# A change to a kernel

A Trainium2 kernel in raw Bass. Each change is traced through the code before it is run; then its result is given, and at the end why.

## The inputs

The reference program's inputs, by name, type and shape:

~~~text
x: float32 [128, 32, 512]
itok_B_0_15: int32 [128]
itok_B_3_7: int32 [128]
L0_cond_weights: float32 [16, 32, 32]
L0_ffn_W_base: float32 [512, 512]
L0_ffn_b_base: float32 [512]
L0_ffn_W_gate: float32 [8, 512]
L0_ffn_A: float32 [8, 16, 512]
L0_ffn_B: float32 [8, 512, 16]
L1_cond_A: float32 [8, 512, 16]
L1_cond_B: float32 [8, 16, 512]
L1_ffn_gate_w: float32 [16, 512]
L1_ffn_bias: float32 [16]
L1_ffn_Wg: float32 [16, 256, 512]
L1_ffn_Wu: float32 [16, 256, 512]
L1_ffn_Wd: float32 [16, 512, 256]
L1_ffn_Sg: float32 [256, 512]
L1_ffn_Su: float32 [256, 512]
L1_ffn_Sd: float32 [512, 256]
~~~

## The kernel

This version passes the check below. Parts that the changes do not touch are left out, as marked.

~~~python
from contextlib import ExitStack
import concourse.bass as bass
from concourse import mybir
F32 = mybir.dt.float32
F32R = mybir.dt.float32r
I32 = mybir.dt.int32
U32 = mybir.dt.uint32
ALU = mybir.AluOpType
ACT = mybir.ActivationFunctionType
AX = mybir.AxisListType
P = 128
BATCH, SEQ, D = 128, 32, 512
TOK = BATCH * SEQ
NT = TOK // P
BPT = P // SEQ
KC = D // P
E0, K0, R = 8, 2, 16
E1, K1, I1 = 16, 4, 256
IC = I1 // P
NE = E1 + 1
NA = 8
GU = 2 * I1
REGION = TOK + P
SPARE = E1
NS = TOK * K1 // P + SPARE
ROWS = E1 * REGION + SPARE * P
U = 4
V = 8
ROW = R + 4
A_COL, W_COL, T_COL = R, R + 1, R + 2
AHEAD = 5
def adaln_ffn_kernel(nc, x, cond, adapters, batch_adapters, cond_w, base_w, base_b, gate_lora0, lora_b0, adapter_b,
                     adapter_a, gate1, bias1, gate_up, down, out):
    q_rows = nc.dram_tensor("q_rows", [ROWS, ROW], F32).ap()
    t_rows = nc.dram_tensor("t_rows", [TOK, ROW], F32).ap()
    acc = nc.dram_tensor("acc", [TOK + (1 + U) * P, D], F32).ap()
    xr = x.rearrange("b s d -> (b s) d")
    outr = out.rearrange("b s d -> (b s) d")
    with ExitStack() as ctx:
        def sb(name, shape, dt=F32):
            return ctx.enter_context(nc.sbuf_tensor(name, shape, dt))
        def sem(name):
            return ctx.enter_context(nc.semaphore(name))
        bank = [ctx.enter_context(nc.psum_tensor(f"bank{i}", [P, 512], F32)) for i in range(8)]
# ... lines 45 to 54 left out
        row_t = sb("row_t", [P, V, ROW])
# ... lines 56 to 60 left out
        def sb1(name, shape, dt=F32):
            return first_use.enter_context(nc.sbuf_tensor(name, shape, dt))
        wd_raw = sb1("wd_raw", [P, NE * IC, D])
        stage = [sb1(f"stage{b}", [P, KC, GU])[:, :, :] for b in range(2)]
        with nc.sbuf_tensor("base_w_hi", [P, KC, D], F32R) as base_w_hi:
# ... lines 66 to 76 left out
        cond_row = sb1("cond_row", [P, NT], U32)
# ... lines 78 to 81 left out
        base_w_lo = sb1("base_w_lo", [P, KC, D], F32R)
# ... lines 83 to 100 left out
        yT_hi = sb1("yT_hi", [P, 2, KC, P], F32R)
        yT_lo = sb1("yT_lo", [P, 2, KC, P], F32R)
        hw = sb1("hw", [P, E0, R])
        hwT_hi = sb1("hwT_hi", [P, P], F32R)
        hwT_lo = sb1("hwT_lo", [P, P], F32R)
# ... lines 106 to 113 left out
        exp0 = sb1("exp0", [P, K0])
# ... lines 115 to 118 left out
        exp1 = sb1("exp1", [P, E1])
# ... lines 120 to 126 left out
        mask = sb1("mask", [P, 2, E1], F32R)
        rk = sb1("rk", [P, E1])
        rowno = sb1("rowno", [P, E1])
        iota_s = sb1("iota_s", [1, NS])
        ge = sb1("ge", [1, NS, E1])
        ts = yT[0:1, :, :, :].rearrange("p s c t -> p (s c t)")[:, 0:4 * NS].rearrange("p (a n) -> p a n", a=4)
        first_use.close()
        wd_lo = sb("wd_lo", [P, NE * IC, D], F32R)
        tok_i = sb("tok_i", [P, U], U32)
        qxT = sb("qxT", [P, 2, P])
        sg = sb("sg", [P, 2, I1])
        z = sb("z", [P, 2, I1])
        z_hi = sb("z_hi", [P, 2, IC, P], F32R)
        z_lo = sb("z_lo", [P, 2, IC, P], F32R)
        y_sb = sb("y_sb", [P, U, D])
        m_tile = sb("m_tile", [P, 2, GU])
        behind = 3 * KC * GU - U - 2 * (P + 2 * I1 + 2 * IC * P + GU) - U * D
        sb("behind", [P, behind])
        wd_hi = sb("wd_hi", [P, NE * IC, D], F32R)
        sums = m_all[:, 0:V, :]
        s = {n: sem(n) for n in (
            "made", "consts", "cond_in", "small_in", "cond_row", "gl0_in", "base_w_in", "lb0_in", "ab_in", "aa_in",
            "split_hi", "split_lo", "gate_q_mm", "gate_q_ready", "ci_ready", "bd_ready", "xb_ready",
            "hwT_hi", "yT_mm", "yT_ready", "yT_hi", "yT_lo", "h_mm", "d_ready", "exp0", "r0_step", "hw_ready", "hwT_mm",
            "hwT_lo", "base_mm", "r_mm", "x1_ready", "x1T_mm", "x1T_ready", "q_mm", "qT_ready", "s_mm", "exp1", "r1_step", "w_ready", "mask_ready", "rank_mm", "rank_step",
            "rank_done", "row_step", "rows_ready", "wd_in", "zeros_out",
            "m_mm", "m_ready", "t_step", "pad_ready", "tables", "pads", "spare_out", "wd_hi", "wd_lo",
            "qx_ready", "qx_mm", "qxT_ready", "gu_mm", "silu", "z_ready", "z_hi", "z_lo", "m_tile",
            "y_mm", "y_ready", "tok_ready", "out_ready",
            "dve_held", "pool_held")}
        def ring(name, n):
            return [sem(f"{name}{i}") for i in range(n)]
        x_in, w_in, x1_out, scat, t_out = (ring(n, U) for n in ("x_in", "w_in", "x1_out", "scat", "t_out"))
        st_in = ring("st_in", 3)
        row_in = ring("row_in", V)
        added = ring("added", U)
        a_in = ring("a_in", V)
        o_out = ring("o_out", V)
        Y, X1T, HT, H, R0, R1, Q, QT = bank
        RB = (R0, R1)
        FB = (H, R0, R1)
        EARLY = {NT - 4: 0, NT - 3: 1, NT - 1: 2, NT: 3, NT + 1: 4, NT + 2: 5, NT + 3: 6}
        rank_ps = HT[:, P:P + 2 * E1]
        s_ps, q_ps = QT[:, 0:E1], QT[:, E1:E1 + R]
        b_qx, b_gu, b_y = Y, (X1T, HT), (Q, QT, R0, R1)
        def back(u, p, lag, n):
            d = p - lag
            return u + d // n, d % n
        def live(u, p, n, count):
            return not isinstance(u, int) or 0 <= n * u + p < count
        def late(u, p, n, k):
            return not isinstance(u, int) or n * u + p >= k
        def adds(u, p):
            return 16 * (V // U * u + p // U) + 16
        def passes(eng, n, count, lag, lead, body, most_lead=None, after_lead=None, start=None):
            first = -(-(lag + n) // n)
            last = (count - (lead if most_lead is None else most_lead)) // n
            for i in range(-lead if start is None else start, first * n):
                body(i // n, i % n)
                if i == 0 and after_lead:
                    after_lead()
            with eng.Fori(first, last) as u:
                for p in range(n):
                    body(u, p)
            for i in range(last * n, count + lag):
                body(i // n, i % n)
        def stage_of(e):
            if e < 4:
                return e % 2, 16 * (e // 2) + 16
            b = (e + 1) % 3
            return b, 16 * ((e + 1) // 3) + (0 if b == 2 else 16)
        block = ctx.enter_context(nc.Block())
        @block.sync
        def _(sp):
            def step(u, p):
                t = U * u + p
                if live(u, p, U, NT):
                    if late(u, p, U, U):
                        sp.wait_ge(s["x1_ready"], t - U + 1)
                    sp.dma_start(xt[:, p, :], xr[bass.ts(t, P), :]).then_inc(x_in[p], 16)
                    if isinstance(u, int) and t == 0:
                        sp.dma_start(gl0_sb[:, :, :], gate_lora0).then_inc(s["gl0_in"], 16)
                        sp.wait_ge(s["cond_in"], 16 * BPT)
                        sp.dma_start(stage[1], base_w).then_inc(s["base_w_in"], 16)
                    if isinstance(u, int) and t == 1:
                        sp.dma_start(lb0_sb[:, :], lora_b0).then_inc(s["lb0_in"], 16)
                        sp.dma_start(ab_sb[:, :, :], adapter_b).then_inc(s["ab_in"], 16)
                        sp.dma_start(aa_sb[:, :, :], adapter_a).then_inc(s["aa_in"], 16)
                        sp.dma_start(g1_sb[:, :, :], gate1).then_inc(s["aa_in"], 16)
                        sp.wait_ge(s["made"], 7)
                        sp.dma_start(acc[TOK:TOK + P, :], zero_tile[:, :]).then_inc(s["zeros_out"], 16)
                        sp.wait_ge(s["consts"], 5)
                        for n in range(SPARE):
                            sp.dma_start(q_rows[E1 * REGION + n * P:E1 * REGION + (n + 1) * P, :],
                                         pad_row[:, 1 + n % U, :]).then_inc(s["spare_out"], 16)
                    if isinstance(u, int) and t == U - 1:
                        sp.wait_ge(s["split_lo"], 1)
                        sp.wait_ge(s["split_hi"], 1)
                        for b in range(2):
                            sp.dma_start(stage[b], gate_up[b]).then_inc(st_in[b], 16)
                v, w = back(u, p, 2, U)
                if live(v, w, U, NT):
                    sp.dma_start(wd_raw[:, bass.ds(U * v + w, 1), :], down[:, bass.ds(U * v + w, 1), :])\
                        .then_inc(s["wd_in"], 16)
                v, w = back(u, p, 6, U)
                if live(v, w, U, NT):
                    sp.wait_ge(s["x1_ready"], U * v + w + 1)
                    sp.dma_start(acc[bass.ts(U * v + w, P), :], x1[:, w, :]).then_inc(x1_out[w], 16)
                    sp.wait_ge(s["w_ready"], U * v + w + 1)
                    sp.dma_start(t_rows[bass.ts(U * v + w, P), :], rows[:, w, 0, :]).then_inc(t_out[w], 16)
            passes(sp, U, NT, 6, 0, step)
            for n in range(NT, NE * IC):
                sp.dma_start(wd_raw[:, n, :], down[:, n, :]).then_inc(s["wd_in"], 16)
            with sp.Fori(4, (NE + 1) // 3) as u:
                for b in range(3):
                    sp.wait_ge(s["m_mm"], 3 * u + b - 3)
                    sp.dma_start(stage[b], gate_up[3 * u + b - 1]).then_inc(st_in[b], 16)
            sp.wait_ge(s["tables"], 3)
            sp.wait_ge(s["pads"], 16 * E1)
# ... lines 246 to 249 left out
            def free_row(t, u, p, n):
                if late(u, p, V, V) or n:
                    sp.wait_ge(s["qx_ready"], t - V + 1)
                    sp.wait_ge(s["tok_ready"], t - V + 1)
            def tile_step(u, p):
                t = V * u + p
                free_row(t, u, p, 0)
                row = sp.value_load(tile_row[0:1, bass.ds(t, 1)], min_val=0, max_val=ROWS - P)
                sp.dma_start(row_t[:, p, :], q_rows[bass.ds(row, P), :]).then_inc(row_in[p], 16)
            passes(sp, V, NS, 0, 0, tile_step)
            def load_shared(u, p):
                t = V * u + p
                sp.wait_ge(s["qx_ready"], NS + t - V + 1)
                if isinstance(u, int) and t < V:
                    sp.wait_ge(s["tok_ready"], NS + t - V + 1)
                sp.dma_start(row_t[:, p, :], t_rows[bass.ts(t, P), :]).then_inc(row_in[p], 16)
            def load_sums(u, p):
                sp.dma_start(sums[:, p, :], acc[bass.ts(V * u + p, P), :]).then_inc(a_in[p], 16)
            def store_out(u, p):
                t = V * u + p
                sp.wait_ge(s["out_ready"], t + 1)
                sp.dma_start(outr[bass.ts(t, P), :], sums[:, p, :]).then_inc(o_out[p], 16)
# ... lines 272 to 276 left out
            def last_step(u, p):
                v, w = back(u, p, 1 - V, V)
                if live(v, w, V, NT) and late(u, p, V, 1):
                    load_shared(v, w)
                v, w = back(u, p, -AHEAD, V)
                if live(v, w, V, NT):
                    if late(v, w, V, V):
                        sp.wait_ge(o_out[w], 16 * v)
                    load_sums(v, w)
                v, w = back(u, p, 1, V)
                if live(v, w, V, NT):
                    store_out(v, w)
# ... lines 289 to 292 left out
        def _(pool):
            def fill(dst, **how):
                return pool.iota(dst, allow_small_or_imprecise_dtypes=True, **how)
# ... lines 296 to 300 left out
            pool.memset(zero_tile[:, :], 0.0).then_inc(s["made"], 1)
# ... lines 302 to 316 left out
            def gather_cond(u, p):
                if late(u, p, U, U):
                    pool.wait_ge(s["bd_ready"], U * u + p - U + 1)
                pool.tensor_copy(cidx[:, p:p + 1], cond_row[:, bass.ds(U * u + p, 1)]).then_inc(s["ci_ready"], 1)
                pool.wait_ge(s["ci_ready"], U * u + p + 1)
                pool.sem_inc(s["pool_held"])
                pool.indirect_dma_start(
                    out=wrow[:, p, :], out_offset=None, in_=cond_w,
                    in_offset=bass.IndirectOffsetOnAxis(ap=cidx[:, p:p + 1], axis=0)).then_inc(w_in[p], 16)
# ... lines 326 to 367 left out
            def add_step(u, p):
# ... lines 369 to 371 left out
                for d in range(1, U):
                    v, w = back(u, p, d, V)
                    if late(u, p, V, d):
                        pool.wait_ge(added[w % U], adds(v, w) + new)
                pool.wait_ge(s["tok_ready"], t + 1)
                pool.wait_ge(s["y_ready"], t + 1)
                pool.sem_inc(s["pool_held"])
# ... lines 379 to 383 left out
        def _(act):
            for b in range(BPT):
                act.dma_start(cond_i[b * SEQ:(b + 1) * SEQ, :], cond[b:b + 1, :].broadcast_to([SEQ, NT]))\
                    .then_inc(s["cond_in"], 16)
            act.wait_ge(s["cond_in"], 16 * BPT)
            for b in range(BPT):
                act.dma_start(adapter_i[b * SEQ:(b + 1) * SEQ, :], adapters[b:b + 1, :].broadcast_to([SEQ, NT]))\
                    .then_inc(s["small_in"], 16)
            act.dma_start(base_b_sb[:, :], base_b.rearrange("(a d) -> a d", a=1).broadcast_to([P, D]))\
                .then_inc(s["small_in"], 16)
            act.dma_start(bias_sb[:, :], bias1.rearrange("(a d) -> a d", a=1).broadcast_to([P, E1]))\
                .then_inc(s["small_in"], 16)
            act.dma_start(batch_i[:, :], batch_adapters.rearrange("(a d) -> a d", a=1).broadcast_to([P, BATCH]))\
                .then_inc(s["small_in"], 16)
            act.wait_ge(s["base_w_in"], 16)
            act.copy(base_w_hi[:, :, :], stage[1]).then_inc(s["split_hi"], 1)
            def load_stage(e):
                b = stage_of(e)[0]
                act.dma_start(stage[b], gate_up[e]).then_inc(st_in[b], 16)
            def fold(e):
                act.wait_ge(s["m_mm"], e + 1)
                act.copy(m_all[:, e, :], (H if e < 3 else FB[e % 3])[:, :]).then_inc(s["m_ready"], 1)
            def step(u, p):
                i = U * u + p if isinstance(u, int) else None
                if i == NT:
                    act.wait_ge(s["base_mm"], NT)
                    load_stage(4)
                if i is not None and i > NT:
# ... lines 412 to 414 left out
                if live(v, w, U, NT):
                    t = U * v + w
                    act.wait_ge(s["hwT_mm"], t + 1)
                    if late(v, w, U, 1):
                        act.wait_ge(s["r_mm"], t)
                    act.copy(hwT_hi[:, :], HT[:, 0:P]).then_inc(s["hwT_hi"], 1)
                if live(u, p, U, NT):
                    act.wait_ge(s["d_ready"], U * u + p + 1)
                    act.activation(exp0[:, :], d0[:, :], ACT.Exp, accum_out=sum0[:, 0:1]).then_inc(s["exp0"], 1)
                v, w = back(u, p, -1, U)
                if live(v, w, U, NT):
                    t = U * v + w
                    act.wait_ge(s["yT_mm"], t + 1)
                    if late(v, w, U, 2):
                        act.wait_ge(s["base_mm"], t - 1)
                    act.copy(yT[:, w % 2, :, :].rearrange("p c t -> p (c t)"), Y[:, :]).then_inc(s["yT_ready"], 1)
                    act.copy(yT_hi[:, w % 2, :, :].rearrange("p c t -> p (c t)"), Y[:, :]).then_inc(s["yT_hi"], 1)
                v, w = back(u, p, 2, U)
                if live(v, w, U, NT):
                    t = U * v + w
                    act.wait_ge(s["x1T_mm"], t + 1)
                    if late(v, w, U, 1):
                        act.wait_ge(s["q_mm"], t)
                    act.copy(x1T[:, :, :].rearrange("p c t -> p (c t)"), X1T[:, :]).then_inc(s["x1T_ready"], 1)
                if i in EARLY and i < NT:
                    fold(EARLY[i])
                    load_stage((2, 3, 5)[EARLY[i]])
                v, w = back(u, p, 3, U)
                if live(v, w, U, NT):
                    t = U * v + w
                    act.wait_ge(s["s_mm"], t + 1)
                    if late(v, w, U, 1):
                        act.wait_ge(s["mask_ready"], t)
                    act.activation(exp1[:, :], s_ps, ACT.Exp, scale=-1.0).then_inc(s["exp1"], 1)
                    if late(v, w, U, U):
                        act.wait_ge(scat[w], 16 * K1 * v)
# ... lines 451 to 456 left out
            def first_gate():
                act.wait_ge(s["gate_q_mm"], 1)
                act.copy(gate_q[:, 0:E1], Q[:, 0:E1]).then_inc(s["gate_q_ready"], 1)
            passes(act, U, NT, 3, 1, step, after_lead=first_gate)
            def high(e):
                act.copy(wd_hi[:, bass.ds(2 * e, 2), :], wd_raw[:, bass.ds(2 * e, 2), :]).then_inc(s["wd_hi"], 1)
            for e in (5, 6, 7):
                fold(e)
                load_stage(e + 3)
            act.wait_ge(s["wd_in"], 16 * NE * IC)
            act.wait_ge(s["pad_ready"], 1)
            act.wait_ge(s["t_step"], 12)
            act.wait_ge(s["zeros_out"], 16)
            for p in range(U):
                act.wait_ge(added[p], 16)
            act.wait_ge(s["row_step"], NT)
            act.wait_ge(s["rows_ready"], NT)
            for p in range(U):
                act.wait_ge(scat[p], 16 * K1 * (NT // U))
                act.wait_ge(x1_out[p], 16 * (NT // U))
                act.wait_ge(t_out[p], 16 * (NT // U))
            for e in range(8, NE):
                fold(e)
                if e == 11:
                    act.wait_ge(s["tables"], 3)
                for n in range(3 * (e - 8), min(3 * (e - 8) + 3, NE)):
                    high(n)
            def silu(t, i, p):
                act.wait_ge(s["gu_mm"], t + 1)
                if i is None or i >= 2:
                    act.wait_ge(s["z_ready"], t - 1)
                act.activation(sg[:, p % 2, :], b_gu[p % 2][:, 0:I1], ACT.Silu).then_inc(s["silu"], 1)
            def z_high(t, i, p):
                act.wait_ge(s["z_ready"], t + 1)
                if i is None or i >= 2:
                    act.wait_ge(s["y_mm"], t - 1)
                act.copy(z_hi[:, p % 2, :, :].rearrange("p c t -> p (c t)"), z[:, p % 2, :]).then_inc(s["z_hi"], 1)
            def turned(t, i, p):
                act.wait_ge(s["qx_mm"], t + 1)
                if i is None or i >= 2:
                    act.wait_ge(s["gu_mm"], t - 1)
                act.copy(qxT[:, p % 2, :], b_qx[:, 0:P]).then_inc(s["qxT_ready"], 1)
            def index(u, p):
                return V * u + p if isinstance(u, int) else None
            def tile_step(u, p):
                t = V * u + p
                if live(u, p, V, NS):
                    silu(t, index(u, p), p)
                v, w = back(u, p, 1, V)
                if live(v, w, V, NS):
                    z_high(V * v + w, index(v, w), w)
                v, w = back(u, p, -1, V)
                if live(v, w, V, NS):
                    turned(V * v + w, index(v, w), w)
                v, w = back(u, p, 2, V)
                if live(v, w, V, NS):
                    act.wait_ge(s["y_mm"], V * v + w + 1)
                    if late(v, w, V, U):
                        act.wait_ge(added[w % U], adds(v, w))
                    act.activation(y_sb[:, w % U, :], b_y[w % U][:, :], ACT.Copy, scale=row_t[:, w, W_COL:W_COL + 1])\
                        .then_inc(s["y_ready"], 1)
            def last_step(u, p):
                t = NS + V * u + p
                if live(u, p, V, NT):
                    silu(t, None, p)
                v, w = back(u, p, 1, V)
                if live(v, w, V, NT):
                    z_high(NS + V * v + w, None, w)
                v, w = back(u, p, -1, V)
                if live(v, w, V, NT):
                    turned(NS + V * v + w, None, w)
            def step(u, p):
                tile_step(u, p)
                i = V * u + p - NS if isinstance(u, int) else -V
                if i >= -1:
                    last_step(i // V, i % V)
# ... lines 533 to 535 left out
        def _(pe):
            def mm(o, lhsT, rhs, start, stop):
                return pe.matmul(o, lhsT, rhs, start=start, stop=stop)
            def mm_split(o, left, right, start, stop):
                mm(o, left[0], right[0], start, False)
                mm(o, left[1], right[0], False, False)
                return mm(o, left[0], right[1], False, stop)
            def fold(e, bank, b, loaded):
                pe.wait_ge(st_in[b], loaded)
                for c in range(KC):
                    last = mm(bank[:, :], aa_sb[:, c, :], stage[b][:, c, :], c == 0, c == KC - 1)
                last.then_inc(s["m_mm"], 1)
            def step(u, p):
# ... lines 549 to 559 left out
                if live(u, p, U, NT):
# ... lines 561 to 566 left out
                    if i is not None and i - 1 in EARLY:
                        pe.wait_ge(s["m_ready"], EARLY[i - 1] + 1)
                    for c in range(KC):
                        last = mm(H[:, 0:E0 + E0 * R], yT[:, p % 2, c, :], gl0_sb[:, c, :], c == 0, c == KC - 1)
                    last.then_inc(s["h_mm"], 1)
                v, w = back(u, p, -1, U)
                if live(v, w, U, NT):
# ... lines 574 to 576 left out
                    if late(v, w, U, 1):
                        pe.wait_ge(s["yT_lo"], t)
                    for c in range(KC):
                        last = mm(Y[:, c * P:(c + 1) * P], xt[:, w, c * P:(c + 1) * P],
                                  bd[:, w % 2, :, :].rearrange("p b d -> p (b d)"), True, True)
                    last.then_inc(s["yT_mm"], 1)
                v, w = back(u, p, 1, U)
                if live(v, w, U, NT):
                    t = U * v + w
                    pe.wait_ge(s["hw_ready"], t + 1)
                    if late(v, w, U, 1):
                        pe.wait_ge(s["hwT_lo"], t)
                    if late(v, w, U, 4):
                        pe.wait_ge(s["rank_done"], t - 3)
                    pe.transpose(HT[:, 0:P], hw[:, :, :].rearrange("p e r -> p (e r)"), ident[:, :])\
                        .then_inc(s["hwT_mm"], 1)
                v, w = back(u, p, 2, U)
                if live(v, w, U, NT):
                    t = U * v + w
                    pe.wait_ge(s["x1_ready"], t + 1)
                    if late(v, w, U, 1):
                        pe.wait_ge(s["x1T_ready"], t)
                    for c in range(KC):
                        last = pe.transpose(X1T[:, c * P:(c + 1) * P], x1[:, w, c * P:(c + 1) * P], ident[:, :])
                    last.then_inc(s["x1T_mm"], 1)
                if live(u, p, U, NT):
                    t = U * u + p
                    pe.wait_ge(s["yT_lo"], t + 1)
                    if isinstance(u, int) and t == 0:
                        pe.wait_ge(s["split_hi"], 1)
                        pe.wait_ge(s["split_lo"], 1)
                    if late(u, p, U, 2):
                        pe.wait_ge(s["x1_ready"], t - 1)
                    for c in range(KC):
                        last = mm_split(RB[p % 2][:, :], (yT_hi[:, p % 2, c, :], yT_lo[:, p % 2, c, :]),
                                        (base_w_hi[:, c, :], base_w_lo[:, c, :]), c == 0, False)
                    last.then_inc(s["base_mm"], 1)
                    if i in EARLY:
                        pe.wait_ge(s["hw_ready"], t + 1)
                        fold(EARLY[i], H, *stage_of(EARLY[i]))
                v, w = back(u, p, 4, U)
                if live(v, w, U, NT):
                    t = U * v + w
                    pe.wait_ge(s["mask_ready"], t + 1)
                    pe.wait_ge(s["hwT_lo"], min(t + 4, NT) if isinstance(u, int) else t + 4)
                    mm(rank_ps[:, 0:E1], tri_r[:, :], mask[:, w % 2, :], True, True)
                    mm(rank_ps[:, E1:2 * E1], ones_r[:, :], mask[:, w % 2, :], True, True).then_inc(s["rank_mm"], 1)
                v, w = back(u, p, 3, U)
                if live(v, w, U, NT):
                    t = U * v + w
                    pe.wait_ge(s["qT_ready"], t + 1)
                    if late(v, w, U, 1):
                        pe.wait_ge(s["exp1"], t)
                        pe.wait_ge(s["row_step"], t)
                    mm(QT[:, 0:E1 + R], qT[:, w % 2, :], gate_q[:, :], True, True).then_inc(s["s_mm"], 1)
                v, w = back(u, p, 2, U)
                if live(v, w, U, NT):
                    t = U * v + w
                    pe.wait_ge(s["x1T_ready"], t + 1)
                    if isinstance(u, int) and t == 0:
                        pe.wait_ge(s["ab_in"], 16)
                        pe.wait_ge(s["gate_q_ready"], 2)
                    if late(v, w, U, 1):
                        pe.wait_ge(s["qT_ready"], t)
                    for c in range(KC):
                        last = mm(Q[:, 0:P], ab_sb[:, c, :], x1T[:, c, :], c == 0, c == KC - 1)
                    last.then_inc(s["q_mm"], 1)
                v, w = back(u, p, 1, U)
                if live(v, w, U, NT):
                    t = U * v + w
                    pe.wait_ge(s["hwT_lo"], t + 1)
                    if isinstance(u, int) and t == 0:
                        pe.wait_ge(s["split_lo"], 2)
                    mm_split(RB[w % 2][:, :], (hwT_hi[:, :], hwT_lo[:, :]), (lb0_hi[:, :], lb0_lo[:, :]),
                             False, True).then_inc(s["r_mm"], 1)
            def first_gate():
                pe.wait_ge(s["aa_in"], 32)
                for c in range(KC):
                    last = mm(Q[:, 0:E1], aa_sb[:, c, :], g1_sb[:, c, :], c == 0, c == KC - 1)
                last.then_inc(s["gate_q_mm"], 1)
            pe.wait_ge(s["consts"], 9)
            passes(pe, U, NT, 4, 1, step, after_lead=first_gate)
            pe.wait_ge(s["m_ready"], 5)
            fold(7, FB[1], *stage_of(7))
            with pe.Fori(3, (NE + 1) // 3) as u:
                for b in range(3):
                    pe.wait_ge(s["m_ready"], 3 * u - 3 + b)
                    fold(3 * u - 1 + b, FB[(b + 2) % 3], b, 16 * u + (0 if b == 2 else 16))
            pe.wait_ge(s["tables"], 3)
            pe.wait_ge(s["rank_done"], NT)
            pe.wait_ge(s["exp1"], NT)
            def part(tensor, e, c, n):
                if isinstance(e, int):
                    return tensor[:, n * e + c, :]
                return tensor[:, bass.ds(e * n + c, 1), :].rearrange("p a n -> p (a n)")
            def gate_up_product(t, i, p, weights):
                pe.wait_ge(s["qxT_ready"], t + 1)
                if i is None or i >= 2:
                    pe.wait_ge(s["z_ready"], t - 1)
                for c in range(2 * IC):
                    cols = slice(c * P, (c + 1) * P)
                    last = mm(b_gu[p % 2][:, cols], weights[:, cols], qxT[:, p % 2, :], True, True)
                last.then_inc(s["gu_mm"], 1)
            def turn_q(t, i, p):
                pe.wait_ge(s["qx_ready"], t + 1)
                if i is None or i >= 1:
                    pe.wait_ge(s["qxT_ready"], t)
                pe.transpose(b_qx[:, 0:P], qx[:, p % 2, :, :].rearrange("p a r -> p (a r)"), ident[:, :])\
                    .then_inc(s["qx_mm"], 1)
            def down_product(t, p, e, free):
                pe.wait_ge(s["z_lo"], t + 1)
                free()
                for c in range(IC):
                    last = mm_split(b_y[p % U][:, :], (z_hi[:, p % 2, c, :], z_lo[:, p % 2, c, :]),
                                    (part(wd_hi, e, c, IC), part(wd_lo, e, c, IC)), c == 0, c == IC - 1)
                last.then_inc(s["y_mm"], 1)
            def expert_of(t):
                return pe.value_load(tile_e[0:1, bass.ds(t, 1)], min_val=0, max_val=NE - 1)
            def index(u, p):
                return V * u + p if isinstance(u, int) else None
            def tile_step(u, p):
                v, w = back(u, p, 2, V)
                if live(v, w, V, NS):
                    e = expert_of(V * v + w)
                if live(u, p, V, NS):
                    pe.wait_ge(s["m_tile"], V * u + p + 1)
                    gate_up_product(V * u + p, index(u, p), p, m_tile[:, p % 2, :])
                v, w = back(u, p, -1, V)
                if live(v, w, V, NS):
                    turn_q(V * v + w, index(v, w), w)
                v, w = back(u, p, 2, V)
                if live(v, w, V, NS):
                    t = V * v + w
                    def free():
                        if late(v, w, V, U):
                            pe.wait_ge(s["y_ready"], t - U + 1)
                        elif w == 0:
                            pe.wait_ge(s["m_ready"], NE)
                            pe.wait_ge(s["wd_hi"], NE)
                            pe.wait_ge(s["wd_lo"], NE)
                    down_product(t, w, e, free)
            def last_step(u, p):
# ... lines 719 to 726 left out
                    def free():
                        if late(v, w, V, U):
                            pe.wait_ge(s["out_ready"], t - U + 1)
                        else:
                            pe.wait_ge(s["y_ready"], NS + t - U + 1)
                    down_product(NS + t, w, NE - 1, free)
            def step(u, p):
                tile_step(u, p)
                i = V * u + p - NS if isinstance(u, int) else -V
                if i >= -1:
                    last_step(i // V, i % V)
# ... lines 738 to 740 left out
        def _(dve):
            def low(out_, exact, high, what):
                dve.tensor_tensor(out_, exact, high.bitcast(F32), ALU.subtract).then_inc(s[what], 1)
            dve.wait_ge(s["made"], 4)
            dve.tensor_scalar(c_i[:, :], part_i[:, :], SEQ - 1, None, ALU.bitwise_and).then_inc(s["t_step"], 1)
            dve.tensor_scalar(own_i[:, :], part_i[:, :], R.bit_length() - 1, None, ALU.arith_shift_right)\
# ... lines 747 to 749 left out
            dve.tensor_copy(own[:, :], own_i[:, :]).then_inc(s["t_step"], 1)
            dve.tensor_copy(part_f[:, :], part_i[:, :]).then_inc(s["t_step"], 1)
            dve.wait_ge(s["cond_in"], 16 * BPT)
            dve.wait_ge(s["t_step"], 5)
            dve.tensor_scalar(cond_row[:, :], cond_i[:, :], float(SEQ), c_f[:, 0:1], ALU.mult, ALU.add)\
                .then_inc(s["cond_row"], 1)
            dve.wait_ge(s["consts"], 5)
            dve.tensor_reduce(gate_q[:, E1:E1 + R], ident[:, :].rearrange("p (a r) -> p r a", a=NA), AX.X, ALU.add)\
                .then_inc(s["gate_q_ready"], 1)
            dve.wait_ge(s["split_hi"], 1)
            low(base_w_lo[:, :, :], stage[1], base_w_hi[:, :, :], "split_lo")
            dve.wait_ge(s["consts"], 9)
            dve.tensor_copy(rowno[:, :], region_f[:, :]).then_inc(s["t_step"], 1)
            dve.tensor_copy(tri_r[:, :], tri[:, :]).then_inc(s["t_step"], 1)
            dve.tensor_copy(ones_r[:, :], ones[:, :]).then_inc(s["t_step"], 1)
            dve.wait_ge(s["t_step"], 8)
            def later_inputs():
                dve.wait_ge(s["lb0_in"], 16)
                dve.tensor_copy(lb0_hi[:, :], lb0_sb[:, :]).then_inc(s["t_step"], 1)
                dve.wait_ge(s["small_in"], 16 * (BPT + 3))
                dve.tensor_copy(head[:, :, A_COL - R], adapter_i[:, :]).then_inc(s["t_step"], 1)
                dve.tensor_copy(batch_a[:, :], batch_i[:, :]).then_inc(s["t_step"], 1)
                dve.wait_ge(s["t_step"], 11)
                low(lb0_lo[:, :], lb0_sb[:, :], lb0_hi[:, :], "split_lo")
            def routing(zero, one, rank):
# ... lines 775 to 778 left out
                if live_rank:
                    dve.wait_ge(s["rank_mm"], t2 + 1)
                    dve.tensor_tensor(rk[:, :], rank_ps[:, 0:E1], rowno[:, :], ALU.add).then_inc(s["rank_step"], 1)
                if live1:
                    dve.wait_ge(s["exp1"], t1 + 1)
                    dve.tensor_scalar(score[:, 0, :], exp1[:, :], 1.0, None, ALU.add).then_inc(s["r1_step"], 1)
                if live_rank:
                    dve.wait_ge(s["rank_step"], at2 + 1)
                    dve.tensor_tensor(rowno[:, :], rowno[:, :], rank_ps[:, E1:2 * E1], ALU.add)\
                        .then_inc(s["rank_done"], 1)
                    dve.tensor_tensor(ohr[:, :, :], oh[:, :, :],
                                      rk[:, :].rearrange("p (a e) -> p a e", a=1).broadcast_to([P, K1, E1]),
                                      ALU.mult).then_inc(s["rank_step"], 1)
                if live1:
                    dve.wait_ge(s["r1_step"], at1 + 1)
                    dve.reciprocal(score[:, 1, :], score[:, 0, :]).then_inc(s["r1_step"], 1)
                if live0:
                    dve.wait_ge(s["h_mm"], t0 + 1)
                    dve.sem_inc(s["dve_held"])
                    dve.max(top0[:, :], H[:, 0:E0]).then_inc(s["r0_step"], 1)
                if live_rank:
                    dve.wait_ge(s["rank_step"], at2 + 2)
                    dve.tensor_reduce(slot_f[:, :], ohr[:, :, :], AX.X, ALU.add).then_inc(s["rank_step"], 1)
# ... lines 802 to 821 left out
                    dve.tensor_copy(slot_i[:, p2, :], slot_f[:, :]).then_inc(s["rank_step"], 1)
# ... lines 823 to 832 left out
                    dve.tensor_reduce(sum1[:, 0:1], top1[:, 0:K1], AX.X, ALU.add).then_inc(s["r1_step"], 1)
# ... lines 834 to 848 left out
                    dve.tensor_scalar(sum1[:, 1:2], sum1[:, 0:1], 1e-20, None, ALU.add).then_inc(s["r1_step"], 1)
# ... lines 850 to 853 left out
                if live1:
                    dve.wait_ge(s["r1_step"], at1 + 8)
                    with nc.allow_low_precision(reason="sums of a few 0s and at most one 1 are exact"):
                        dve.tensor_reduce(mask[:, p1 % 2, :], oh[:, :, :].rearrange("p k e -> p e k"), AX.X,
                                          ALU.add).then_inc(s["mask_ready"], 1)
                    dve.reciprocal(sum1[:, 2:3], sum1[:, 1:2]).then_inc(s["r1_step"], 1)
                if live0:
                    if late(u0, p0, U, 1):
                        dve.wait_ge(s["hwT_mm"], t0)
                    dve.wait_ge(s["r0_step"], at0 + 6)
                    dve.scalar_tensor_tensor(
                        out=hw[:, :, :], in0=H[:, E0:E0 + E0 * R].rearrange("p (e r) -> p e r", e=E0),
                        scalar=sum0[:, 1:2],
                        in1=w0[:, :].rearrange("p (e a) -> p e a", a=1).broadcast_to([P, E0, R]),
                        op0=ALU.mult, op1=ALU.mult).then_inc(s["hw_ready"], 1)
                if live1:
                    dve.wait_ge(s["rows_ready"], t1 + 1)
                    dve.wait_ge(s["r1_step"], at1 + 9)
                    dve.tensor_scalar(rows[:, p1, :, W_COL], top1[:, 0:K1], sum1[:, 2:3], None, ALU.mult)\
                        .then_inc(s["w_ready"], 1)
            def step(u, p):
                v, w = back(u, p, 2, U)
                if live(v, w, U, NT):
                    dve.wait_ge(s["xb_ready"], U * v + w + 1)
                    dve.wait_ge(s["r_mm"], U * v + w + 1)
                    if late(v, w, U, U):
                        dve.wait_ge(x1_out[w], 16 * v)
                    dve.tensor_tensor(x1[:, w, :], RB[w % 2][:, :], xt[:, w, :], ALU.add)\
                        .then_inc(s["x1_ready"], 1)
                routing((u, p), back(u, p, 4, U), back(u, p, 5, U))
                v, w = back(u, p, 1, U)
                if live(v, w, U, NT):
                    dve.wait_ge(s["hwT_hi"], U * v + w + 1)
                    if late(v, w, U, 1):
                        dve.wait_ge(s["r_mm"], U * v + w)
                    low(hwT_lo[:, :], HT[:, 0:P], hwT_hi[:, :], "hwT_lo")
                    dve.wait_ge(s["yT_mm"], U * v + w + 1)
                    dve.tensor_tensor(xt[:, w, :], xt[:, w, :], base_b_sb[:, :], ALU.add).then_inc(s["xb_ready"], 1)
                v, w = back(u, p, -1, U)
                if live(v, w, U, NT):
                    dve.wait_ge(s["yT_hi"], U * v + w + 1)
                    low(yT_lo[:, w % 2, :, :].rearrange("p c t -> p (c t)"), Y[:, :],
                        yT_hi[:, w % 2, :, :].rearrange("p c t -> p (c t)"), "yT_lo")
                v, w = back(u, p, 2, U)
                if live(v, w, U, NT):
                    t = U * v + w
                    dve.wait_ge(s["q_mm"], t + 1)
                    if late(v, w, U, 2):
                        dve.wait_ge(s["s_mm"], t - 1)
                    dve.scalar_tensor_tensor(
                        out=qT[:, w % 2, :].rearrange("p (b d) -> p b d", b=BPT),
                        in0=batch_a[:, bass.ds(BPT * t, BPT)].rearrange("p (b a) -> p b a", a=1)
                        .broadcast_to([P, BPT, SEQ]),
                        scalar=own[:, :], in1=Q[:, 0:P].rearrange("p (b d) -> p b d", b=BPT),
                        op0=ALU.is_equal, op1=ALU.mult).then_inc(s["qT_ready"], 1)
            passes(dve, U, NT, 5, 1, step, after_lead=later_inputs)
            n = [11]
            def link(ins):
                ins.then_inc(s["t_step"], 1)
                n[0] += 1
                dve.wait_ge(s["t_step"], n[0])
# ... lines 915 to 948 left out
            def index(u, p):
                return V * u + p if isinstance(u, int) else None
            def product_z(t, i, p):
                dve.wait_ge(s["silu"], t + 1)
                if i is None or i >= 2:
                    dve.wait_ge(s["z_lo"], t - 1)
                dve.tensor_tensor(z[:, p % 2, :], sg[:, p % 2, :], b_gu[p % 2][:, I1:GU], ALU.mult)\
                    .then_inc(s["z_ready"], 1)
            def z_low(t, i, p):
                dve.wait_ge(s["z_hi"], t + 1)
                if i is None or i >= 2:
                    dve.wait_ge(s["y_mm"], t - 1)
                low(z_lo[:, p % 2, :, :].rearrange("p c t -> p (c t)"), z[:, p % 2, :],
                    z_hi[:, p % 2, :, :].rearrange("p c t -> p (c t)"), "z_lo")
            def spread(u, p, base):
                t = base + V * u + p
                dve.wait_ge(row_in[p], 16 * (base // V + u) + 16)
                if base or late(u, p, V, 2):
                    dve.wait_ge(s["qx_mm"], t - 1)
                dve.scalar_tensor_tensor(
                    out=qx[:, p % 2, :, :], in0=iota_a[:, :, :], scalar=row_t[:, p, A_COL:A_COL + 1],
                    in1=row_t[:, p:p + 1, 0:R].broadcast_to([P, NA, R]), op0=ALU.is_equal, op1=ALU.mult)\
                    .then_inc(s["qx_ready"], 1)
            def fetch_weights(u, p, e):
                t = V * u + p
                if late(u, p, V, 2):
                    dve.wait_ge(s["gu_mm"], t - 1)
                else:
                    dve.wait_ge(s["m_ready"], NE)
                dve.tensor_copy(m_tile[:, p % 2, :], m_all[:, bass.ds(e, 1), :].rearrange("p a n -> p (a n)"))\
                    .then_inc(s["m_tile"], 1)
            def tile_step(u, p):
                v, w = back(u, p, -2, V)
                if live(v, w, V, NS):
                    e = dve.value_load(tile_e[0:1, bass.ds(V * v + w, 1)], min_val=0, max_val=NE - 1)
                v, w = back(u, p, 3, V)
                if live(v, w, V, NS):
                    if late(v, w, V, U):
                        dve.wait_ge(added[w % U], adds(v, w))
                    dve.wait_ge(s["y_ready"], V * v + w + 1)
                    dve.tensor_copy(tok_i[:, w % U:w % U + 1], row_t[:, w, T_COL:T_COL + 1]).then_inc(s["tok_ready"], 1)
                if live(u, p, V, NS):
                    product_z(V * u + p, index(u, p), p)
                v, w = back(u, p, 1, V)
                if live(v, w, V, NS):
                    z_low(V * v + w, index(v, w), w)
                v, w = back(u, p, -2, V)
                if live(v, w, V, NS):
                    spread(v, w, 0)
                    fetch_weights(v, w, e)
# ... lines 999 to 1014 left out
            def step(u, p):
                tile_step(u, p)
                i = V * u + p - NS if isinstance(u, int) else -V
                if i >= -2:
                    last_step(i // V, i % V)
            passes(dve, V, NS, 3, 2, step)
            passes(dve, V, NT, U, 2, last_step, start=3)
def kernel(x, itok_B_0_15, itok_B_3_7, L0_cond_weights, L0_ffn_W_base, L0_ffn_b_base, L0_ffn_W_gate, L0_ffn_A,
# ... lines 1023 to 1027 left out
    def arr(a):
        return np.asarray(a)
    def chunks(wt):
        return wt.reshape(KC, P, -1).transpose(1, 0, 2)
# ... lines 1032 to 1055 left out
    args = [nc.dram_tensor(n, a.shape, mybir.dt.from_np(a.dtype), kind="ExternalInput").ap()
            for n, a in arrays.items()]
    args.append(nc.dram_tensor("out_0", (BATCH, SEQ, D), F32, kind="ExternalOutput").ap())
# ... lines 1059 to 1062 left out
~~~

## The check

Each version is built for the chip and then run in the instruction-level simulator with its race detector on. The run must end, and the outputs must be finite and agree with the reference within bounds. A version can fail by a data race, a semaphore race, a deadlock, NaN or inf, wrong values, a read of memory that it has not written, or a refusal by the build. The simulator fills memory that was never written with NaN and refuses most reads of bytes that still belong to an earlier tile.

## Change 1, to the kernel above

~~~diff
--- before.py
+++ after.py
@@ -133,22 +133,24 @@
         first_use.close()
         wd_lo = sb("wd_lo", [P, NE * IC, D], F32R)
         tok_i = sb("tok_i", [P, U], U32)
+        m_tile = sb("m_tile", [P, 2, GU])
         qxT = sb("qxT", [P, 2, P])
         sg = sb("sg", [P, 2, I1])
         z = sb("z", [P, 2, I1])
         z_hi = sb("z_hi", [P, 2, IC, P], F32R)
         z_lo = sb("z_lo", [P, 2, IC, P], F32R)
         y_sb = sb("y_sb", [P, U, D])
-        m_tile = sb("m_tile", [P, 2, GU])
         behind = 3 * KC * GU - U - 2 * (P + 2 * I1 + 2 * IC * P + GU) - U * D
         sb("behind", [P, behind])
         wd_hi = sb("wd_hi", [P, NE * IC, D], F32R)
         sums = m_all[:, 0:V, :]
         s = {n: sem(n) for n in (
-            "made", "consts", "cond_in", "small_in", "cond_row", "gl0_in", "base_w_in", "lb0_in", "ab_in", "aa_in",
+            "made", "consts", "cond_in", "small_in", "cond_row", "gl0_in", "lb0_in", "ab_in", "aa_in",
             "split_hi", "split_lo", "gate_q_mm", "gate_q_ready", "ci_ready", "bd_ready", "xb_ready",
-            "hwT_hi", "yT_mm", "yT_ready", "yT_hi", "yT_lo", "h_mm", "d_ready", "exp0", "r0_step", "hw_ready", "hwT_mm",
-            "hwT_lo", "base_mm", "r_mm", "x1_ready", "x1T_mm", "x1T_ready", "q_mm", "qT_ready", "s_mm", "exp1", "r1_step", "w_ready", "mask_ready", "rank_mm", "rank_step",
+            "hwT_hi", "yT_mm", "yT_ready", "yT_hi", "yT_lo", "h_mm", "d_ready", "exp0", "r0_step",
+            "hw_ready", "hwT_mm",
+            "hwT_lo", "base_mm", "r_mm", "x1_ready", "x1T_mm", "x1T_ready", "q_mm", "qT_ready", "s_mm", "exp1",
+            "r1_step", "w_ready", "mask_ready", "rank_mm", "rank_step",
             "rank_done", "row_step", "rows_ready", "wd_in", "zeros_out",
             "m_mm", "m_ready", "t_step", "pad_ready", "tables", "pads", "spare_out", "wd_hi", "wd_lo",
             "qx_ready", "qx_mm", "qxT_ready", "gu_mm", "silu", "z_ready", "z_hi", "z_lo", "m_tile",
@@ -158,6 +160,7 @@
             return [sem(f"{name}{i}") for i in range(n)]
         x_in, w_in, x1_out, scat, t_out = (ring(n, U) for n in ("x_in", "w_in", "x1_out", "scat", "t_out"))
         st_in = ring("st_in", 3)
+        base_w_in = ring("base_w_in", 2)
         row_in = ring("row_in", V)
         added = ring("added", U)
         a_in = ring("a_in", V)
@@ -207,7 +210,9 @@
                     if isinstance(u, int) and t == 0:
                         sp.dma_start(gl0_sb[:, :, :], gate_lora0).then_inc(s["gl0_in"], 16)
                         sp.wait_ge(s["cond_in"], 16 * BPT)
-                        sp.dma_start(stage[1], base_w).then_inc(s["base_w_in"], 16)
+                        for n in range(2):
+                            half = slice(n * KC // 2, (n + 1) * KC // 2)
+                            sp.dma_start(stage[1][:, half, :], base_w[:, half, :]).then_inc(base_w_in[n], 16)
                     if isinstance(u, int) and t == 1:
                         sp.dma_start(lb0_sb[:, :], lora_b0).then_inc(s["lb0_in"], 16)
                         sp.dma_start(ab_sb[:, :, :], adapter_b).then_inc(s["ab_in"], 16)
@@ -220,8 +225,8 @@
                             sp.dma_start(q_rows[E1 * REGION + n * P:E1 * REGION + (n + 1) * P, :],
                                          pad_row[:, 1 + n % U, :]).then_inc(s["spare_out"], 16)
                     if isinstance(u, int) and t == U - 1:
-                        sp.wait_ge(s["split_lo"], 1)
-                        sp.wait_ge(s["split_hi"], 1)
+                        sp.wait_ge(s["split_lo"], 2)
+                        sp.wait_ge(s["split_hi"], 2)
                         for b in range(2):
                             sp.dma_start(stage[b], gate_up[b]).then_inc(st_in[b], 16)
                 v, w = back(u, p, 2, U)
@@ -395,8 +400,6 @@
                 .then_inc(s["small_in"], 16)
             act.dma_start(batch_i[:, :], batch_adapters.rearrange("(a d) -> a d", a=1).broadcast_to([P, BATCH]))\
                 .then_inc(s["small_in"], 16)
-            act.wait_ge(s["base_w_in"], 16)
-            act.copy(base_w_hi[:, :, :], stage[1]).then_inc(s["split_hi"], 1)
             def load_stage(e):
                 b = stage_of(e)[0]
                 act.dma_start(stage[b], gate_up[e]).then_inc(st_in[b], 16)
@@ -429,6 +432,11 @@
                         act.wait_ge(s["base_mm"], t - 1)
                     act.copy(yT[:, w % 2, :, :].rearrange("p c t -> p (c t)"), Y[:, :]).then_inc(s["yT_ready"], 1)
                     act.copy(yT_hi[:, w % 2, :, :].rearrange("p c t -> p (c t)"), Y[:, :]).then_inc(s["yT_hi"], 1)
+                if i == -1:
+                    for n in range(2):
+                        half = slice(n * KC // 2, (n + 1) * KC // 2)
+                        act.wait_ge(base_w_in[n], 16)
+                        act.copy(base_w_hi[:, half, :], stage[1][:, half, :]).then_inc(s["split_hi"], 1)
                 v, w = back(u, p, 2, U)
                 if live(v, w, U, NT):
                     t = U * v + w
@@ -475,7 +483,7 @@
                 act.wait_ge(scat[p], 16 * K1 * (NT // U))
                 act.wait_ge(x1_out[p], 16 * (NT // U))
                 act.wait_ge(t_out[p], 16 * (NT // U))
-            for e in range(8, NE):
+            for e in range(8, E1):
                 fold(e)
                 if e == 11:
                     act.wait_ge(s["tables"], 3)
@@ -508,6 +516,8 @@
                 v, w = back(u, p, -1, V)
                 if live(v, w, V, NS):
                     turned(V * v + w, index(v, w), w)
+                if isinstance(u, int) and V * u + p == 0:
+                    fold(E1)
                 v, w = back(u, p, 2, V)
                 if live(v, w, V, NS):
                     act.wait_ge(s["y_mm"], V * v + w + 1)
@@ -603,8 +613,8 @@
                     t = U * u + p
                     pe.wait_ge(s["yT_lo"], t + 1)
                     if isinstance(u, int) and t == 0:
-                        pe.wait_ge(s["split_hi"], 1)
-                        pe.wait_ge(s["split_lo"], 1)
+                        pe.wait_ge(s["split_hi"], 2)
+                        pe.wait_ge(s["split_lo"], 2)
                     if late(u, p, U, 2):
                         pe.wait_ge(s["x1_ready"], t - 1)
                     for c in range(KC):
@@ -646,7 +656,7 @@
                     t = U * v + w
                     pe.wait_ge(s["hwT_lo"], t + 1)
                     if isinstance(u, int) and t == 0:
-                        pe.wait_ge(s["split_lo"], 2)
+                        pe.wait_ge(s["split_lo"], 3)
                     mm_split(RB[w % 2][:, :], (hwT_hi[:, :], hwT_lo[:, :]), (lb0_hi[:, :], lb0_lo[:, :]),
                              False, True).then_inc(s["r_mm"], 1)
             def first_gate():
@@ -658,10 +668,13 @@
             passes(pe, U, NT, 4, 1, step, after_lead=first_gate)
             pe.wait_ge(s["m_ready"], 5)
             fold(7, FB[1], *stage_of(7))
-            with pe.Fori(3, (NE + 1) // 3) as u:
+            with pe.Fori(3, NE // 3) as u:
                 for b in range(3):
                     pe.wait_ge(s["m_ready"], 3 * u - 3 + b)
                     fold(3 * u - 1 + b, FB[(b + 2) % 3], b, 16 * u + (0 if b == 2 else 16))
+            for e in range(NE // 3 * 3 - 1, E1):
+                pe.wait_ge(s["m_ready"], e - 2)
+                fold(e, FB[e % 3], *stage_of(e))
             pe.wait_ge(s["tables"], 3)
             pe.wait_ge(s["rank_done"], NT)
             pe.wait_ge(s["exp1"], NT)
@@ -704,6 +717,9 @@
                 v, w = back(u, p, -1, V)
                 if live(v, w, V, NS):
                     turn_q(V * v + w, index(v, w), w)
+                if isinstance(u, int) and V * u + p == 0:
+                    pe.wait_ge(s["m_ready"], E1 - 2)
+                    fold(E1, FB[E1 % 3], *stage_of(E1))
                 v, w = back(u, p, 2, V)
                 if live(v, w, V, NS):
                     t = V * v + w
@@ -756,8 +772,6 @@
             dve.wait_ge(s["consts"], 5)
             dve.tensor_reduce(gate_q[:, E1:E1 + R], ident[:, :].rearrange("p (a r) -> p r a", a=NA), AX.X, ALU.add)\
                 .then_inc(s["gate_q_ready"], 1)
-            dve.wait_ge(s["split_hi"], 1)
-            low(base_w_lo[:, :, :], stage[1], base_w_hi[:, :, :], "split_lo")
             dve.wait_ge(s["consts"], 9)
             dve.tensor_copy(rowno[:, :], region_f[:, :]).then_inc(s["t_step"], 1)
             dve.tensor_copy(tri_r[:, :], tri[:, :]).then_inc(s["t_step"], 1)
@@ -894,6 +908,11 @@
                     dve.wait_ge(s["yT_hi"], U * v + w + 1)
                     low(yT_lo[:, w % 2, :, :].rearrange("p c t -> p (c t)"), Y[:, :],
                         yT_hi[:, w % 2, :, :].rearrange("p c t -> p (c t)"), "yT_lo")
+                if isinstance(u, int) and U * u + p == -1:
+                    for n in range(2):
+                        half = slice(n * KC // 2, (n + 1) * KC // 2)
+                        dve.wait_ge(s["split_hi"], n + 1)
+                        low(base_w_lo[:, half, :], stage[1][:, half, :], base_w_hi[:, half, :], "split_lo")
                 v, w = back(u, p, 2, U)
                 if live(v, w, U, NT):
                     t = U * v + w
@@ -974,6 +993,8 @@
                 if late(u, p, V, 2):
                     dve.wait_ge(s["gu_mm"], t - 1)
                 else:
+                    dve.wait_ge(s["m_ready"], E1)
+                if isinstance(u, int) and t == 2:
                     dve.wait_ge(s["m_ready"], NE)
                 dve.tensor_copy(m_tile[:, p % 2, :], m_all[:, bass.ds(e, 1), :].rearrange("p a n -> p (a n)"))\
                     .then_inc(s["m_tile"], 1)
@@ -986,7 +1007,8 @@
                     if late(v, w, V, U):
                         dve.wait_ge(added[w % U], adds(v, w))
                     dve.wait_ge(s["y_ready"], V * v + w + 1)
-                    dve.tensor_copy(tok_i[:, w % U:w % U + 1], row_t[:, w, T_COL:T_COL + 1]).then_inc(s["tok_ready"], 1)
+                    dve.tensor_copy(tok_i[:, w % U:w % U + 1], row_t[:, w, T_COL:T_COL + 1])\
+                        .then_inc(s["tok_ready"], 1)
                 if live(u, p, V, NS):
                     product_z(V * u + p, index(u, p), p)
                 v, w = back(u, p, 1, V)
~~~

### Trace

1. The diff, hunk by hunk.
 - `m_tile` moves from after `y_sb` to after `tok_i`, so `qxT`, `sg`, `z`, `z_hi`, `z_lo` and `y_sb` shift up by 1024 floats.
 - Semaphore `base_w_in` becomes a ring of two. The other semaphore lines are rewrapped.
 - SP loads `base_w` into `stage[1]` in two halves. Its waits on `split_lo` and `split_hi` become 2.
 - ACT's `base_w_hi` copy moves into step i == -1, in halves.
 - ACT's late fold loop ends at `E1`, and `fold(E1)` goes into tile step 0.
 - PE waits: `split_hi` 2, `split_lo` 2, and 3 for `lb0`.
 - PE's fold loop is cut to u = 3, 4. Folds 14 and 15 are unrolled, and fold 16 goes into tile step 0 (bank FB[1] = R0, stage 2).
 - DVE's `base_w_lo` split moves into step -1, in halves.
 - `fetch_weights` waits for `m_ready` 16 at first, and for 17 at t == 2.
 - The `tok_ready` line is rewrapped.

2. Layout, in floats after `wd_lo`, which has the size of `wd_raw`. The term `behind = 3 * KC * GU - ...` implies three stages of 2048 floats: 0–2048, 2048–4096, 4096–6144. The third is presumably made in the lines left out.
 - Old `m_tile` lay at about 4356–5380, in stage 2.
 - New places, to within a few floats: `tok_i` 0–4, `m_tile` 4–1028, `qxT` 1028–1284, `sg` 1284–1796, `z` 1796–2308, `z_hi` 2308–2820, `z_lo` 2820–3332, `y_sb` 3332–5380.
 - The sum is unchanged, so `wd_hi` stays where it was.

3. Can a tile buffer overwrite a stage that a fold still reads? Expert 14 has `stage_of` b = 15 % 3 = 0, expert 15 has b = 1, expert 16 has b = 2.
 - `m_tile` in stage 0 is first written by DVE after `dve.wait_ge(s["m_ready"], E1)`. `m_ready` 16 follows ACT's `act.wait_ge(s["m_mm"], e + 1)` with e = 15, so folds 14 and 15 have finished reading. Both slots (t = 0 and 1) take the `else` branch.
 - `qxT` and `sg` are written by ACT after its own `fold(15)`, hence after `m_mm` 16.
 - `z` and `z_lo` are DVE writes after the same `m_ready` 16. `z_hi` is an ACT write.
 - All these lie below 4096, outside stage 2.

4. `y_sb` reaches into stage 2 (slot 1 from 4096 on, slots 2 and 3 wholly). Does it hit fold 16's source? The first write is in ACT's step 2, after `y_mm` 1. ACT's own `fold(E1)` in step 0 waited for `m_mm` 17 before that. The read of stage 2 is over, and the load it depended on too, since PE waits `st_in[2]` first. Closed by ACT's program order plus that wait.

5. Stage counts for the moved folds. `stage_of(14)` gives (0, 16*5+16 = 96); the removed u = 5 trip gave 80 + 16 = 96. `stage_of(15)` gives (1, 96). `stage_of(16)` gives (2, 16*5 = 80). On stage 2 the loads are experts 4, 7, 10, 13, 16, five times 16 = 80. SP's loop still runs u = 4, 5 and loads 11 to 16, the last after `m_mm` 14, when fold 13 has left stage 2. Range `NE // 3 * 3 - 1` = 14 to 15 follows u = 4's last fold, 13. None is skipped or doubled.

6. Banks. Fold 14 uses FB[2] = R1 after `m_ready` 12, so ACT has read fold 11 out. Fold 15 uses H after 13. Fold 16 uses R0 after `m_ready` 14, so fold 13's copy has completed. R0 is also `b_y[2]`: can down product 2 overwrite R0 before ACT copies fold 16? Down product 0 in step 2 waits `m_ready` NE = 17, and PE issues product 2 later. Tile-phase products before that use X1T, HT and Y only.

7. Does moving fold 16 close a cycle? By engine at step 0:
 - PE: gate-up 0 (needs `m_tile` 1, `qxT_ready` 1), `turn_q(1)`, fold 16.
 - ACT: `silu(0)`, `turned(1)`, `fold(16)`.
 - DVE: `product_z(0)`, spread 2, then `fetch_weights` t = 2, waiting for 17.
 PE needs `qx_ready` 2, given by DVE in step -1, and `m_ready` 14. ACT needs `gu_mm` 1 and `qx_mm` 2, both issued by PE ahead of or independent of DVE's new wait. DVE's new wait needs only ACT's fold. The chain ends. PE's gate-up 2 needs `m_tile` 3, after fold 16 in its own order.
 The wait on `tables` now precedes fold 16. Its producers are partly left out (DVE lines 915 to 948, Pool lines 326 to 367). Nothing printed ahead of it asks for `m_ready` 17.

8. Does `high` lose a trip? n runs 3*(e-8) up to 17: e = 8 to 13 covers 0–16. e = 14 to 16 have empty ranges, so the shortened loop still makes `wd_hi` 17, and e == 11 still waits `tables`.

9. Is `m_all[:, 16]` read early? Tiles 0 and 1 wait only for 16, and `e` could be 16 by its bound. Routed work has 128 tiles' worth of rows over experts 0 to 15, with 16 spare tiles. The lines that build `tile_e` are left out. If expert regions come in order, the first two tiles belong to experts below 16. From t = 2 the wait is 17: t == 2 falls at DVE step 0, in the unrolled head (i from -2 to 15), so the `isinstance` test holds. PE's shared use of `m_all[16]` follows its own wait for NE.

10. The base split. `half` is 0:2, then 2:4. `stage[1]` is an access pattern already sliced by c elsewhere; `base_w` has the same KC axis. Each half has its own semaphore, so a full 16 means landed, matching the Trainium skill's page on DMA, which asks for one semaphore per transfer in flight. ACT waits `base_w_in[n]`, copies, and posts `split_hi`; DVE waits n + 1 and reads both halves through that. The fp32r output is again written by a copy and by a subtract in SBUF.

11. Does step -1 run? `passes` for ACT and DVE has lead 1, so i = -1 (u = -1, p = 3) is first, with int u. ACT: wait `yT_mm` 1, copies, then halves. SP issues `base_w` at t = 0 after `cond_in` only. `yT_mm` 1 needs x tile 0 and the gathered rows, which hang on `cond_row`, issued by DVE before its passes. SP's wait at t = 3 follows its loads of x 0 to 3. No engine waits behind its own duty.

12. `split_lo` counts: base halves 1 and 2 in step -1, `lb0` 3 from `later_inputs` after i == 0. All come from DVE in order. PE asks 2 for base, 3 for `lb0_lo`; SP asks 2 before `gate_up[1]` overwrites `stage[1]`. Consistent.

13. Removed waits: ACT's and DVE's early ones on the split. What followed them on DVE reads `region_f`, `tri`, `ones`, covered by `consts` 9. ACT's next work waits `yT_mm`. `aa_sb`, read later by fold 16: before, `wd_hi` writes and `spread` were already unordered with fold 16, so it cannot lie under those. The buffers under the stages are the only others first written in the tile phase before fold 16.

14. Forecast: no printed line yields a fault. The riskiest new access is DVE's `m_tile` write into stage 0, where fold 14 reads. It is closed by `dve.wait_ge(s["m_ready"], E1)`. The remaining doubt is `tile_e` for tiles 0 and 1 and the lines left out. A pass is expected.

Verdict before the run: it passes the check (chance of passing: 85 in 100).

### Result

The version passed the check.

## Why change 1 passed

A near version failed with a semaphore race:

~~~text
SemaphoreRace: Activation (I-1950) waits for semaphore $106 base_w_in >= 16, which can be met by SP (I-55) (incremented it to 16) and also by SP (I-56) (incremented it to 32): on hardware the wait may pass after either.
~~~

From that version to this one:

~~~diff
--- before.py
+++ after.py
@@ -134,4 +134,5 @@
         wd_lo = sb("wd_lo", [P, NE * IC, D], F32R)
         tok_i = sb("tok_i", [P, U], U32)
+        m_tile = sb("m_tile", [P, 2, GU])
         qxT = sb("qxT", [P, 2, P])
         sg = sb("sg", [P, 2, I1])
@@ -140,5 +141,4 @@
         z_lo = sb("z_lo", [P, 2, IC, P], F32R)
         y_sb = sb("y_sb", [P, U, D])
-        m_tile = sb("m_tile", [P, 2, GU])
         behind = 3 * KC * GU - U - 2 * (P + 2 * I1 + 2 * IC * P + GU) - U * D
         sb("behind", [P, behind])
@@ -146,5 +146,5 @@
         sums = m_all[:, 0:V, :]
         s = {n: sem(n) for n in (
-            "made", "consts", "cond_in", "small_in", "cond_row", "gl0_in", "base_w_in", "lb0_in", "ab_in", "aa_in",
+            "made", "consts", "cond_in", "small_in", "cond_row", "gl0_in", "lb0_in", "ab_in", "aa_in",
             "split_hi", "split_lo", "gate_q_mm", "gate_q_ready", "ci_ready", "bd_ready", "xb_ready",
             "hwT_hi", "yT_mm", "yT_ready", "yT_hi", "yT_lo", "h_mm", "d_ready", "exp0", "r0_step",
@@ -161,4 +161,5 @@
         x_in, w_in, x1_out, scat, t_out = (ring(n, U) for n in ("x_in", "w_in", "x1_out", "scat", "t_out"))
         st_in = ring("st_in", 3)
+        base_w_in = ring("base_w_in", 2)
         row_in = ring("row_in", V)
         added = ring("added", U)
@@ -210,7 +211,7 @@
                         sp.dma_start(gl0_sb[:, :, :], gate_lora0).then_inc(s["gl0_in"], 16)
                         sp.wait_ge(s["cond_in"], 16 * BPT)
-                        for c in range(0, KC, KC // 2):
-                            sp.dma_start(stage[1][:, c:c + KC // 2, :], base_w[:, c:c + KC // 2, :])\
-                                .then_inc(s["base_w_in"], 16)
+                        for n in range(2):
+                            half = slice(n * KC // 2, (n + 1) * KC // 2)
+                            sp.dma_start(stage[1][:, half, :], base_w[:, half, :]).then_inc(base_w_in[n], 16)
                     if isinstance(u, int) and t == 1:
                         sp.dma_start(lb0_sb[:, :], lora_b0).then_inc(s["lb0_in"], 16)
@@ -435,5 +436,5 @@
                     for n in range(2):
                         half = slice(n * KC // 2, (n + 1) * KC // 2)
-                        act.wait_ge(s["base_w_in"], 16 * n + 16)
+                        act.wait_ge(base_w_in[n], 16)
                         act.copy(base_w_hi[:, half, :], stage[1][:, half, :]).then_inc(s["split_hi"], 1)
                 v, w = back(u, p, 2, U)
~~~

The change splits the load of `base_w` into two DMAs that are in flight together, and ACT copies each half as it lands. The easiest place to break was the count of those arrivals.

The near version put both halves on one semaphore and had ACT wait `16 * n + 16`. The message names that wait: `base_w_in >= 16` can be met by SP (I-55), which took it to 16, and by SP (I-56), which took it to 32. The Trainium skill's page on DMA gives the chip's reason: a DMA's 16 increments come from engines that finish independently, so two transfers sharing a semaphore can reach 16 before the first has wholly landed.

Here `base_w_in = ring("base_w_in", 2)` gives each half its own semaphore, `.then_inc(base_w_in[n], 16)` posts to it, and `act.wait_ge(base_w_in[n], 16)` can be met only by that half. DVE reads behind `split_hi` n + 1.

The other moved work is closed as well. `m_tile`, now over stage 0, is first written after `dve.wait_ge(s["m_ready"], E1)`, when folds 14 and 15 have been read and copied out. `y_sb`, which reaches stage 2, is first written after ACT's own `fold(E1)`.

The trace in hindsight. Step 10 settled the point that the near version got wrong, with the right line; steps 3, 4 and 6 closed the reuse of stages and banks, though step 14 called `m_tile` the riskiest access.

Step 13 is wrong in two places. It says that `spread` was already unordered with fold 16, which held for tile 0 alone: before the change, `fetch_weights` for tile 0 waited for `m_ready` NE, so `spread` for tile 1 came after fold 16, and now it precedes it. Its "only others" also leaves out `row_t`, which SP's `tile_step` loads before fold 16 and which no printed line writes earlier.

Step 9 leaned on a guess about `tile_e` for tiles 0 and 1, step 7 on left-out producers of `tables`, and step 13 on the unseen place of `aa_sb`. The pass shows that none of these failed in the simulated run; it settles nothing about a chip.

To carry over. When one DMA is split into parts that are consumed as they land, check that each part in flight has its own semaphore, since a wait for 16 on a shared one can be met by increments of the other part.
